# A change to a kernel

A Trainium2 kernel in raw Bass. Each change is traced through the code before it is run; then its result is given, and at the end why.

## The inputs

The reference program's inputs, by name, type and shape:

~~~text
x: float32 [16, 128, 512]
ctx_1024: float32 [16, 128, 256]
fside_BxSx2_0: float32 [16, 128, 2]
L0_xattn_Wq: float32 [512, 512]
L0_xattn_Wkv: float32 [256, 1024]
L0_xattn_Wout: float32 [512, 512]
L0_xattn_bout: float32 [512]
L0_ffn_gate_w: float32 [16, 512]
L0_ffn_bias: float32 [16]
L0_ffn_shared_w1: float32 [352, 512]
L0_ffn_shared_w3: float32 [352, 512]
L0_ffn_shared_w2: float32 [512, 352]
L0_ffn_w1: float32 [16, 352, 512]
L0_ffn_w3: float32 [16, 352, 512]
L0_ffn_w2: float32 [16, 512, 352]
~~~

## The kernel

This version passes the check below. Parts that the changes do not touch are left out, as marked.

~~~python
from contextlib import ExitStack
from math import pi
import concourse.bass as bass
from concourse import mybir
F32 = mybir.dt.float32
F16 = mybir.dt.float16
U32 = mybir.dt.uint32
I32 = mybir.dt.int32
ACT = mybir.ActivationFunctionType
ALU = mybir.AluOpType
AX_X = mybir.AxisListType.X
P = 128
B = 16
DIM, CTX_DIM = 512, 256
KC, KCC = DIM // P, CTX_DIM // P
HEADS, HD = 32, 16
PAIRS = HEADS // 2
STACK = 4 * HD
CH = 4
NCH = HEADS // CH
HALF = HEADS // 2
# ... lines 22 to 55 left out
def build(nc, x, ctxT, pos, wq, wkv, wo, bout, gateT, gbias, s13, s2, e13, e2, out):
    with ExitStack() as stack:
        def sb(name, shape, dt=F32):
            return stack.enter_context(nc.sbuf_tensor(name, shape, dt))
        def ps(name, shape, dt=F32):
            return stack.enter_context(nc.psum_tensor(name, shape, dt))
        def sem(name):
            return stack.enter_context(nc.semaphore(name))
        xn2_dram = nc.dram_tensor("xn2_dram", [T, 2 * DIM], F16, kind="Internal").ap()
        xn2T_dram = nc.dram_tensor("xn2T_dram", [T, 2 * DIM], F16, kind="Internal").ap()
        sums_dram = nc.dram_tensor("sums_dram", [HEADS, P], F32, kind="Internal").ap()
# ... lines 67 to 75 left out
        gbias_sb = sb("gbias_sb", [P, E])
        pos_sb = sb("pos_sb", [P, B, 2])
        ident = sb("ident", [P, P])
        ident16 = sb("ident16", [P, P], F16)
        before = sb("before", [P, P], F16)
        ones16 = sb("ones16", [P, P], F16)
        carrier_dve, carrier_pool = sb("carrier_dve", [P, 3]), sb("carrier_pool", [P, 2 * SUB + 1])
        minus_half = sb("minus_half", [P, 1]); eps_of = sb("eps_of", [P, 1])
        angle = sb("angle", [P, B, ROT])
        turns = sb("turns", [P, B, ROT])
        cos_t = sb("cos_t", [P, B, HD])
        sin_t = sb("sin_t", [P, B, HD])
        ctx_sb = sb("ctx_sb", [P, 2, KCC, P])
        ctx16 = sb("ctx16", [P, 2, 2, KCC, P], F16)
        stats1, mv1, rstd1 = sb("stats1", [P, 6]), sb("mv1", [P, 2]), sb("rstd1", [P, 1])
        stats2, mv2, rstd2 = sb("stats2", [P, 6]), sb("mv2", [P, 2]), sb("rstd2", [P, 1])
        xn = sb("xn", [P, DIM])
        xnT = sb("xnT", [P, 2, KC, P], F16)
        rot = sb("rot", [P, 2 * DIM])
        swp = sb("swp", [P, 2 * DIM])
        used_twice_too = sb("used_twice_too", [P, 10 * DIM])
        kT = used_twice_too[:, 4 * DIM:6 * DIM].bitcast(F16).rearrange("p (m t) -> p m t", t=P)
        qT = used_twice_too[:, 8 * DIM:10 * DIM].bitcast(F16).rearrange("p (m t) -> p m t", t=P)
        vpad = used_twice_too[:, 0:4 * DIM].rearrange("p (b h d) -> p b h d", b=2, h=HEADS)
        spread16 = sb("spread16", [2 * HEADS, CH, P], F16)
        negmax = sb("negmax", [P, 2, STACK], F16)
        negmaxT = sb("negmaxT", [P, P], F16)
# ... lines 103 to 110 stand in the diff
        xn2 = sb("xn2", [P, 2, DIM])
        xn2T = sb("xn2T", [P, 2, KC, P], F16)
        logits = sb("logits", [P, B, E])
        score = sb("score", [P, B, E])
        routing = sb("routing", [P, B, E])
        best = sb("best", [P, B, 8])
        best_at = sb("best_at", [P, B, 8], U32)
        chosen = sb("chosen", [P, B, TOPK])
        expert_no = sb("expert_no", [P, E])
        mask = sb("mask", [P, GROUPS, E])
        mask16 = sb("mask16", [P, GROUPS, E], F16)
        work = sb("work", [P, GROUPS, E])
        picked = sb("picked", [P, B, TOPK])
        pick_sum = sb("pick_sum", [P, B])
        gates = sb("gates", [P, B, TOPK])
        tiles_of = sb("tiles_of", [P, E])
        one_e = sb("one_e", [P, E])
        tiles_end = sb("tiles_end", [P, E])
        first_slot = sb("first_slot", [P, E])
        slot = sb("slot", [P, GROUPS])
        slot_tile = sb("slot_tile", [P, GROUPS])
        slot_row = sb("slot_row", [P, GROUPS])
        slot_u = sb("slot_u", [P, GROUPS], U32)
        token_no = sb("token_no", [P, GROUPS])
        row_no = sb("row_no", [P, P])
        spare_no = sb("spare_no", [P, SUBS])
        gate_hi = sb("gate_hi", [P, GROUPS], F16)
# ... lines 138 to 175 left out
        p_qk = ps("p_qk", [P, DIM])
        p_v = ps("p_v", [P, DIM])
        p_sc = [ps(f"p_sc{n}", [P, CH * P]) for n in range(4)]
        p_pv = ps("p_pv", [P, 512])
        p_xT = p_tr[:].rearrange("p c t -> p (c t)").bitcast(F16).rearrange("p (a c t) -> p a c t", a=2, t=P)
        p_neg = p_xT[:, 0, 0, :]
        p_g, p_u, p_hT = p_qk[:, 0:INNER], p_sc[3][:, 0:INNER], p_pv[:, 0:len(ICH) * P]
        p_y = p_sc
        p_rank = p_sc[2][:].rearrange("p (g e) -> p g e", e=E)
        p_total = p_v[:, 0:E]
        p_table = p_v[:, 0:2 * SUBS]
        w_o = sem("w_o"); w_hi = sem("w_hi"); w_lo = sem("w_lo"); ctx_hi = sem("ctx_hi"); ctx_lo = sem("ctx_lo"); w_q = sem("w_q"); w_kv = sem("w_kv"); w_late = sem("w_late"); w_shared = sem("w_shared")
        x_early = sem("x_early"); x_next = sem("x_next"); x_late = sem("x_late"); x_later = [sem("x_later0"), sem("x_later1")]; pos_loaded = sem("pos_loaded")
        ctx_loaded = sem("ctx_loaded")
        cleared = sem("cleared"); ident_ready = sem("ident_ready"); consts = sem("consts"); zeroed = sem("zeroed")
        trig = sem("trig"); sines = sem("sines"); rot_setup = sem("rot_setup"); tables_ready = sem("tables_ready"); w_bout = sem("w_bout");
        ln1_step = sem("ln1_step"); eps1_added = sem("eps1_added"); eps2_added = sem("eps2_added"); rstd1_ready = sem("rstd1_ready")
        xnT_done = sem("xnT_done"); xnT_hi = sem("xnT_hi"); xnT_lo = sem("xnT_lo")
        q_done = sem("q_done"); k_done = sem("k_done"); v_done = sem("v_done"); v_ready = sem("v_ready")
        turned_q, turned_k = sem("turned_q"), sem("turned_k")
        q_rot, k_rot = sem("q_rot"), sem("k_rot")
        q_hi, k_hi = sem("q_hi"), sem("k_hi")
        q_parts, k_parts = sem("q_parts"), sem("k_parts")
        bias_added = sem("bias_added")
        turning = sem("turning")
        qT_ready = [sem(f"qT_ready{g}") for g in range(2)]; kT_ready = [sem(f"kT_ready{g}") for g in range(2)]
# ... lines 202 to 208 stand in the diff
        wo_done = sem("wo_done"); ln2_step = sem("ln2_step"); rstd2_ready = sem("rstd2_ready")
        xn2T_done = sem("xn2T_done"); xn2T_ready = sem("xn2T_ready")
        xn2_hi = sem("xn2_hi"); xn2_lo = sem("xn2_lo")
        xn2_stored = sem("xn2_stored"); xn2T_stored = sem("xn2T_stored"); gate_done = sem("gate_done"); logits_kept = sem("logits_kept")
        gate_exp = sem("gate_exp"); route = sem("route"); masks_ready = sem("masks_ready")
        counted = sem("counted"); experts_known = sem("experts_known"); slots_known = sem("slots_known")
        gates_known = sem("gates_known")
        placed = sem("placed"); table_made = sem("table_made"); table_ready = sem("table_ready")
        w13_loaded = [sem(f"w13_loaded{n}") for n in range(2)]
        w2_loaded = [sem(f"w2_loaded{n}") for n in range(2)]
        from_copied = sem("from_copied"); to_copied = sem("to_copied")
        hi13 = sem("hi13"); lo13 = sem("lo13")
        hi2 = sem("hi2"); lo2 = sem("lo2")
        sems = TileSems(sem)
        out_stored = sem("out_stored"); y_added = sem("y_added")
        x_t = x.rearrange("b p d -> p b d")
        block = stack.enter_context(nc.Block())
        by_pair = vpad.rearrange("p b (m a) d -> p b m (a d)", a=2)
        v_part = bass.AP(by_pair.tensor, by_pair.offset, [by_pair.ap[0], [HEADS * 2 * HD, 2], [4 * HD, PAIRS], [2 * HD + 1, 2], [2, HD]])
        ones_part = bass.AP(by_pair.tensor, by_pair.offset + 1, [by_pair.ap[0], [4 * HD, 2 * PAIRS], [2 * HD - 1, 2], [2, HD]])
        q_part = parts[:, 0:HEADS].rearrange("p h (t u d) -> p h t u d", t=2, u=2)
        k_part = parts[:, HEADS:2 * HEADS]
        k_hi_part = bass.AP(k_part.tensor, k_part.offset, [k_part.ap[0], k_part.ap[1], [3 * HD, 2], [1, HD]])
        k_lo_part = k_part[:, :, HD:3 * HD].rearrange("p h (t d) -> p h t d", t=2)
        def twice_each(rows):
            return rows.rearrange("p (h o d) -> p h o d", o=1, d=HD).broadcast_to([P, HEADS, 2, HD])
# ... lines 235 to 238 left out
        def later(b, n):
            return not isinstance(b, int) or b >= n
        def pipeline(body, eng, first, last, loop_from, loops, ahead=()):
            def step(b, par):
                def on(d, part, *args):
                    if isinstance(b, int) and b + d == 0 and part in ahead:
                        return
                    if not isinstance(b, int) or 0 <= b + d < B:
                        part(b + d, (par + d) % 2, *args)
# ... lines 248 to 258 left out
        def pairs(body, eng, ahead=None, halves=False):
            kinds = ["shared"] * SHARED + ["routed"] * TILES + [None] * 2
            parts = [(u,) for u in range(SUB)] if halves else [()]
            def one(*args):
                for part in parts:
                    if ahead:
                        ahead(*args, *part)
                    body(*args, *part)
# ... lines 267 to 269 left out
            def one_if_used(j, *args):
                for part in parts:
                    if ahead and args[-1][2]:
                        with eng.If(count > j + (1 - SHARED)):
                            ahead(j, *args, *part)
                    body(j, *args, *part)
# ... lines 276 to 295 left out
        def _(sp):
# ... lines 297 to 304 left out
            sp.dma_start(stream[:, 1:2, :], x_t[:, 1:2, :]).then_inc(x_early, 16)
            sp.dma_start(stream[:, 2:4, :], x_t[:, 2:4, :]).then_inc(x_next, 16)
            sp.dma_start(wo_in, wo.rearrange("(c p) n -> p c n", p=P)).then_inc(w_o, 16)
            sp.dma_start(gate_sb[:], gateT.rearrange("(c p) n -> p c n", p=P)).then_inc(w_late, 16)
            sp.dma_start(gbias_sb[:], gbias.partition_broadcast(P)).then_inc(w_late, 16)
            def store_xn2(b, par):
                sp.wait_ge(xn2_lo, b + 1)
                sp.wait_ge(xn2_stored, b * 16 + 16)
                sp.dma_start(xn2_dram[bass.ds(b * P, P)], xn2_parts[:, par].rearrange("p a d -> p (a d)")).then_inc(xn2_stored, 16)
            def store_xn2T(b, par):
                sp.wait_ge(xn2T_ready, b + 1)
                if later(b, 1):
                    sp.wait_ge(xn2T_stored, b * 16)
                sp.dma_start(xn2T_dram[bass.ds(b * P, P)], xn2T[:].rearrange("p a c t -> p (a c t)")).then_inc(xn2T_stored, 16)
            def load_ctx(b, half):
                if later(b, 2):
                    sp.wait_ge(ctx_lo, b - 1)
                sp.wait_ge(ctx_loaded, b * 16)
                sp.dma_start(ctx_sb[:, half], ctxT[bass.ds(b, 1)].rearrange("o (c p) t -> p (o c) t", p=P)).then_inc(ctx_loaded, 16)
            def turn_parts(b, par, to, ready, parts_ready, at, half):
                sp.wait_ge(parts_ready, b + 1)
                if later(b, 1):
                    sp.wait_ge(shifted, b * (NCH // 2) - (2 - 2 * half))
                sp.nop().then_inc(turning, 1)
                heads = slice(at + HALF * half, at + HALF * (half + 1))
                sp.dma_start_transpose(to[:, 8 * half:8 * half + 8, :], parts[:, heads, :].rearrange("p h k -> p (h k)")).then_inc(ready[half], 16)
            def store_sums(b, par):
# ... lines 332 to 338 stand in the diff
                                 weighed[1 - e:P:2 * HD, e].rearrange("p c t -> p (c t)")).then_inc(sums_stored, 16)
            def move_values(b, par):
                if later(b, 1):
                    sp.wait_ge(attn_ready, b)
                for e in range(2):
                    sp.dma_start(values[e:P:2].rearrange("p c t -> p (c t)"), weighed[e:P:2, e].rearrange("p c t -> p (c t)")).then_inc(values_moved, 16)
            def load_sums(b, par):
# ... lines 346 to 353 stand in the diff
                turn_parts(b, par, kT, kT_ready, k_parts, HEADS, half)
            def step(b, on):
                on(1, load_ctx)
                on(-2, turn_k_parts, 1)
                on(-2, turn_q_parts, 1)
                on(-3, store_sums)
                on(-3, load_sums)
                on(-3, move_values)
                on(-6, store_xn2T)
                on(-5, store_xn2)
                on(-1, turn_k_parts, 0)
                on(-1, turn_q_parts, 0)
                if isinstance(b, int) and b == B - 1:
                    sp.wait_ge(xn2T_stored, 2 * 16)
                    sp.dma_start(out[T:T + P], stream[:, 0, :]).then_inc(out_stored, 16)
                    for n in range(2):
                        sp.dma_start(xeT[:, n].rearrange("p a c t -> p (a c t)"), xn2T_dram[n * P:(n + 1) * P]).then_inc(sems.xT_loaded[n], 16)
            pipeline(step, sp, 1, B + 5, 8, (B - 2 - 8) // 2)
            def expert_of(j, kept):
                e = sp.value_load(tile_expert_i[0:1, bass.ds(j - SHARED, 1)], min_val=0, max_val=E - 1)
                new = {"cond": sp.value_load(tile_new[0:1, bass.ds(j - SHARED, 1)], min_val=0, max_val=1)} if kept else {}
                return e, new
            def load_weights(j, par, kept):
                e, new = expert_of(j, kept)
                done = split_no(j - 2) if kept else 1
                sp.wait_ge(lo13, done * KC)
                sp.dma_start(w13[:, par], e13[bass.ds(e, 1)].rearrange("o (c p) n -> p (o c) n", p=P), **new).then_inc(w13_loaded[par], 16)
# ... lines 381 to 404 left out
        def _(pe):
# ... lines 406 to 470 left out
                if cc == 0:
                    pe.wait_ge(negT_ready, b + 1)
                elif cc >= 2:
                    pe.wait_ge(exp_ready, b * NCH + (2 * cc - 2))
                for n in range(CH):
                    for a in range(2):
                        rows = slice(a * STACK, (a + 1) * STACK)
                        pe.matmul(p_scored(2 * cc + a)[:, n * P:(n + 1) * P], kT[rows, CH * cc + n, :], qT[rows, CH * cc + n, :], start=True, stop=False)
                    for a in range(2):
                        rows, at = slice(a * STACK, (a + 1) * STACK), a * STACK + CH * cc + n
                        mm = pe.matmul(p_scored(2 * cc + a)[:, n * P:(n + 1) * P], ident16[rows, at:at + 1].broadcast_to([STACK, P]), negmaxT[rows, :], start=False, stop=True)
                mm.then_inc(shifted, 1)
            def weigh_values(b, par, i):
                if i == 0:
                    pe.wait_ge(v_ready, b + 1)
                    if later(b, 1):
                        pe.wait_ge(attn_ready, b)
                if i == 2:
                    pe.wait_ge(weighed_kept, b * 2 + 1)
                pe.wait_ge(exp_ready, b * NCH + (2 * i + 2))
                for c in (2 * i, 2 * i + 1):
                    at = c % 2 * 2 * P + i % 2 * P
                    for n in range(CH):
                        mm = pe.matmul(p_pv[2 * HD * n:2 * HD * (n + 1), at:at + P], vpad[:, par, head(c, n), :], prob[:, c % RING, n * P:(n + 1) * P],
                                       start=(c % 4 == 0), stop=(c % 4 == 3), skip_group_check=True)
                mm.then_inc(pv_done, 1)
# ... lines 497 to 503 stand in the diff
            def project_out(b, par, c):
                if c == 0:
                    pe.wait_ge(attnT_lo, b + 1)
                    if not later(b, 1):
                        pe.wait_ge(w_lo, KCC + 2 * KC)
                    last_v = B if isinstance(b, int) and b + 3 > B else b + 3
                    pe.wait_ge(v_ready, last_v)
                    if isinstance(b, int) and b + 3 > B:
                        pe.wait_ge(ln2_step, b * 4 - 3)
                mm = product(p_v[:], attnT, wo16, c, KC - 1)
                if c == KC - 1:
                    mm.then_inc(wo_done, 1)
            def xn2_transpose(b, par):
                pe.wait_ge(xn2_lo, b + 1)
                last_xn, last_neg = (min(b + 6, B), min(b + 4, B)) if isinstance(b, int) else (b + 6, b + 4)
                pe.wait_ge(xnT_lo, last_xn)
                pe.wait_ge(negT_ready, last_neg)
                if later(b, 1):
                    pe.wait_ge(logits_kept, b)
                for a in range(2):
                    for c in range(KC):
                        mm = pe.transpose(p_xT[:, a, c, :], xn2_parts[:, par, a, c * P:(c + 1) * P], ident16[:])
                mm.then_inc(xn2T_done, 1)
            def gate_logits(b, par):
                pe.wait_ge(xn2T_ready, b + 1)
                if not later(b, 1):
# ... lines 530 to 535 left out
            def step(b, on):
# ... lines 537 to 555 left out
                if isinstance(b, int) and b == B + 1:
# ... lines 557 to 569 left out
                if isinstance(b, int) and b == B + 1:
# ... lines 571 to 611 left out
            def count():
                pe.wait_ge(masks_ready, 1)
                pe.matmul(p_sc[2][:], before[:], mask16[:].rearrange("p g e -> p (g e)"), start=True, stop=False)
                for g in range(GROUPS - 1):
                    rest = GROUPS - 1 - g
                    pe.matmul(p_rank[:, g + 1:GROUPS, :], ones16[:],
                              mask16[:, g:g + 1, :].broadcast_to([P, rest, E]),
                              start=False, stop=(g == GROUPS - 2))
                for g in range(GROUPS):
                    mm = pe.matmul(p_total, ones16[:], mask16[:, g, :], start=(g == 0), stop=(g == GROUPS - 1))
# ... lines 622 to 663 left out
        def _(act):
            def xnT_copy(b, par):
# ... lines 666 to 668 left out
                act.copy(xnT[:, 0], p_tr[:]).then_inc(xnT_hi, 1)
            def v_copy(b, par):
                act.wait_ge(v_done, b + 1)
                if later(b, 2):
                    act.wait_ge(pv_done, b * 4 - 4)
                act.activation(v_part[:, par], p_v[:].rearrange("p (m a d) -> p m a d", a=2, d=HD), ACT.Copy, scale=1 / W_SCALE).then_inc(v_ready, 1)
            def q_high(b, par):
                act.wait_ge(q_rot, b + 1)
                if later(b, 1):
                    act.wait_ge(qT_ready[0], b * 16)
                    act.wait_ge(qT_ready[1], b * 16)
                act.copy(q_part[:, :, :, 0, :], twice_each(rot[:, 0:DIM])).then_inc(q_hi, 1)
            def k_high(b, par):
                act.wait_ge(k_rot, b + 1)
                if later(b, 1):
                    act.wait_ge(kT_ready[0], b * 16)
                    act.wait_ge(kT_ready[1], b * 16)
                act.copy(k_hi_part, twice_each(rot[:, DIM:2 * DIM])).then_inc(k_hi, 1)
            def exp(b, par, c):
                act.wait_ge(shifted, b * (NCH // 2) + (c // 2 + 1))
                if later(b, 1) or c >= RING:
                    act.wait_ge(pv_done, b * 4 + (c // 2 - 1))
                act.activation(prob[:, c % RING, :], p_scored(c)[:], ACT.Exp, scale=SCALE).then_inc(exp_ready, 1)
            def weighed_copy(b, par, half):
                act.wait_ge(pv_done, b * 4 + (2 * half + 2))
                if later(b, 1):
                    act.wait_ge(sums_stored, b * 32)
                    act.wait_ge(values_moved, b * 32)
                act.copy(weighed[:, :, half], p_pv[:].rearrange("p (e n) -> p e n", e=2)).then_inc(weighed_kept, 1)
            def attnT_high(b, par):
                act.wait_ge(attn_ready, b + 1)
# ... lines 700 to 705 stand in the diff
                    act.wait_ge(gate_done, b)
                    act.wait_ge(xn2T_stored, b * 16)
                act.copy(xn2T[:], p_xT).then_inc(xn2T_ready, 1)
            def xn2_high(b, par):
                act.wait_ge(ln2_step, b * 4 + 4)
                if later(b, 1):
                    act.wait_ge(xn2_stored, b * 16)
                if later(b, 2):
                    act.wait_ge(xn2T_done, b - 1)
                act.copy(xn2_parts[:, par, 0], xn2[:, par]).then_inc(xn2_hi, 1)
            def ctx_high(b, par):
                act.wait_ge(ctx_loaded, b * 16 + 16)
                if later(b, 2):
                    act.wait_ge(k_done, b - 1)
                    act.wait_ge(v_done, b - 1)
                act.copy(ctx16[:, par, 0], ctx_sb[:, par]).then_inc(ctx_hi, 1)
            def weights_high(to, rows, chunks, loaded):
                act.wait_ge(loaded, 16)
                for c in range(chunks):
                    act.activation(to[:, 0, c], rows[:, c], ACT.Copy, scale=W_SCALE).then_inc(w_hi, 1)
            def split_shared13():
                act.wait_ge(w_shared, (KC + len(ICH)) * 16)
                act.wait_ge(q_done, B)
                act.wait_ge(k_done, B)
                act.wait_ge(v_done, B)
                for c in range(KC):
                    act.activation(split["shared"][0][:, 0, c], w13[:, 0, c], ACT.Copy, scale=W_SCALE).then_inc(hi13, 1)
# ... lines 733 to 743 left out
            act.wait_ge(trig, 4)
            act.activation(sin_t[:].rearrange("p b (r two) -> p b r two", two=2)[:, :, :, 1], angle[:], ACT.Sin).then_inc(sines, 1)
            act.activation(cos_t[:].rearrange("p b (r two) -> p b r two", two=2)[:, :, :, 0], turns[:], ACT.Sin).then_inc(sines, 1)
            weights_high(wq16, wq_in, KC, w_q)
            act.dma_start(stream[:, 4:6, :], x_t[:, 4:6, :]).then_inc(x_late, 16)
            act.wait_ge(zeroed, 1)
            def step(b, on):
                on(-3, exp, 0)
                on(-3, exp, 1)
                on(-3, exp, 2)
                on(-1, xnT_copy)
                on(-3, exp, 3)
                on(-4, attnT_high)
                on(-3, exp, 4)
                on(-3, exp, 5)
                on(-3, weighed_copy, 0)
                on(-3, exp, 6)
                on(-3, exp, 7)
                on(-2, v_copy)
                on(0, ctx_high)
                on(-3, weighed_copy, 1)
                on(-1, k_high)
                if isinstance(b, int) and b == B + 2:
                    gate_act(0)
                on(-6, xn2T_copy)
                if isinstance(b, int) and b == B + 1:
                    split_shared13()
# ... lines 771 to 776 stand in the diff
                if isinstance(b, int) and 4 <= b < 4 + len(ICH):
                    i, k = ICH[b - 4]
                    act.dma_start(w2[0:k, 0, b - 4], s2[i:i + k]).then_inc(w_shared, 16)
                if isinstance(b, int) and b in (2, 3):
                    rows = slice(6, 11) if b == 2 else slice(11, B)
                    act.dma_start(stream[:, rows, :], x_t[:, rows, :]).then_inc(x_later[b - 2], 16)
                if isinstance(b, int) and b == 2:
                    weights_high(wo16, wo_in, KC, w_o)
                    act.wait_ge(w_late, 2 * 16)
                    act.activation(gate16[:, 0], gate_sb[:], ACT.Copy, scale=W_SCALE).then_inc(gate_parts, 1)
                if isinstance(b, int) and b == B + 2:
                    split_shared2()
            def xeT_copy(n, u):
                act.wait_ge(sems.xeT_done, n - (B - 1))
                act.wait_ge(sems.u_done, n - 1)
                act.copy(xeT[:, u], p_xT).then_inc(sems.xeT_ready, 1)
            def gate_act(n):
                act.wait_ge(sems.g_done, n + 1)
                if later(n, 1):
                    act.wait_ge(sems.hidden_ready, n)
                act.activation(act_g[:], p_g, ACT.Silu, scale=1 / W_SCALE).then_inc(sems.act_ready, 1)
            pipeline(step, act, 0, B + 2, 8, (B - 8) // 2, ahead=[ctx_high, xnT_copy])
            def load_rows(n, u):
                act.wait_ge(sems.u_done, n - 1)
                act.wait_ge(xn2T_stored, (n + 1) * 16)
                act.dma_start(xeT[:, u].rearrange("p a c t -> p (a c t)"), xn2T_dram[n * P:(n + 1) * P]).then_inc(sems.xT_loaded[u], 16)
            xn2T_copy(B - 3, 1)
            load_rows(2, 0)
            attnT_high(B - 1, 1)
            def hT_high(n):
# ... lines 807 to 809 left out
                act.copy(hiddenT[:, 0], p_hT.rearrange("p (c t) -> p c t", t=P)).then_inc(sems.hT_hi, 1)
            def w13_high(j, par, c):
                if c == 0:
                    if isinstance(j, int) and j == SHARED:
# ... lines 814 to 869 left out
        def _(dve):
            def ln(step, per, at, b, rows, stats, mv, rstd_ready, rstd, to, part):
                base = b * per + at
                if part == "stats":
# ... lines 874 to 877 left out
                else:
                    dve.wait_ge(rstd_ready, b + 1)
                    dve.tensor_scalar(to, rows, mv[:, 0:1], rstd[:, 0:1], ALU.subtract, ALU.mult).then_inc(step, 1)
# ... lines 881 to 901 left out
            def ln2_norm(b, par):
                if later(b, 2):
                    dve.wait_ge(xn2_lo, b - 1)
                ln(ln2_step, 4, 1, b, row(b), stats2, mv2, rstd2_ready, rstd2, xn2[:, par, :], "norm")
            def xnT_low(b, par):
                dve.wait_ge(xnT_hi, b + 1)
                dve.tensor_tensor(xnT[:, 1], p_tr[:], xnT[:, 0], ALU.subtract).then_inc(xnT_lo, 1)
            def weights_low(to, rows, chunks, before_them):
                for c in chunks:
                    dve.wait_ge(w_hi, before_them + c + 1)
                    dve.scalar_tensor_tensor(to[:, 1, c], rows[:, c], W_SCALE, to[:, 0, c], ALU.mult, ALU.subtract).then_inc(w_lo, 1)
            def residual(b, par):
                dve.wait_ge(wo_done, b + 1)
                dve.wait_ge(bias_added, b + 1)
                dve.scalar_tensor_tensor(row(b), p_v[:], 1 / W_SCALE, row(b), ALU.mult, ALU.add).then_inc(ln2_step, 1)
            def turn(rows, at, b, done, turned, kept):
# ... lines 918 to 920 left out
                cos_b = cos_t[:, bass.ds(b, 1), :].broadcast_to([P, HEADS, HD])
                dve.tensor_tensor(rot[:, at:at + DIM].rearrange("p (h d) -> p h d", d=HD), rows.rearrange("p (h d) -> p h d", d=HD), cos_b, ALU.mult).then_inc(turned, 1)
                r4 = rows.rearrange("p (h r two) -> p h r two", two=2, r=ROT)
                s4 = swp[:, at:at + DIM].rearrange("p (h r two) -> p h r two", two=2, r=ROT)
                t4 = sin_t[:, bass.ds(b, 1), :].rearrange("p o (r two) -> p o r two", two=2)
                for side in range(2):
                    dve.tensor_tensor(s4[:, :, :, side], r4[:, :, :, 1 - side], t4[:, :, :, side].broadcast_to([P, HEADS, ROT]), ALU.mult).then_inc(turned, 1)
            def q_turn(b, par):
                turn(p_qk[:], 0, b, q_done, turned_q, q_parts)
            def k_turn(b, par):
                turn(p_qk[:], DIM, b, k_done, turned_k, k_parts)
            def q_sum(b, par):
                dve.wait_ge(turned_q, b * 3 + 3)
                dve.tensor_tensor(rot[:, 0:DIM], rot[:, 0:DIM], swp[:, 0:DIM], ALU.add).then_inc(q_rot, 1)
            def q_low(b, par):
                dve.wait_ge(q_hi, b + 1)
                dve.tensor_tensor(q_part[:, :, :, 1, :], twice_each(rot[:, 0:DIM]), q_part[:, :, :, 0, :], ALU.subtract).then_inc(q_parts, 1)
            def row_max(b, par, c):
                dve.wait_ge(scored, b * (NCH // 2) + (c // 2 + 1))
                if c == 0 and later(b, 1):
                    dve.wait_ge(negT_done, b)
                at = CH * (c // 2)
                dve.tensor_reduce(negmax[:, c % 2, at:at + CH], p_scored(c)[:].rearrange("p (h t) -> p h t", t=P),
                                  AX_X, ALU.max, negate=True).then_inc(max_ready, 1)
            def neg_copy(b, par):
                dve.wait_ge(negT_done, b + 1)
                if later(b, 1):
# ... lines 948 to 963 stand in the diff
                if later(b, 1):
                    dve.wait_ge(attnT_lo, b)
                dve.tensor_tensor(attn[:], p_pv[:].rearrange("p (c t) -> p c t", t=P), values[:], ALU.mult).then_inc(attn_ready, 1)
            def w2_low(to, par, c):
                k = ICH[c][1]
                dve.scalar_tensor_tensor(to[1][0:k, 1, c], w2[0:k, par, c], W_SCALE, to[1][0:k, 0, c],
                                         ALU.mult, ALU.subtract).then_inc(lo2, 1)
            def w13_low(to, par, c):
                dve.scalar_tensor_tensor(to[0][:, 1, c], w13[:, par, c], W_SCALE, to[0][:, 0, c],
                                         ALU.mult, ALU.subtract).then_inc(lo13, 1)
            def split_shared13(chunks):
                dve.wait_ge(w_shared, (KC + len(ICH)) * 16)
                for c in chunks:
                    dve.wait_ge(hi13, c + 1)
                    w13_low(split["shared"], 0, c)
            def split_shared2():
                for c in range(len(ICH)):
                    dve.wait_ge(hi2, c + 1)
                    w2_low(split["shared"], 0, c)
            dve.memset(negmax[:], 0.0)
            dve.memset(hidden[:], 0.0)
            dve.memset(ones_part, 1 / W_SCALE).then_inc(zeroed, 1)
            dve.wait_ge(x_early, 16)
            ln1_stats(0, 0)
            ln1_norm(0, 0)
            dve.wait_ge(pos_loaded, 16)
            half = ROT // 2
            for p in range(2):
                for i in range(half):
                    last = dve.tensor_scalar(angle[:, :, p * half + i], pos_sb[:, :, p], 10000.0 ** (-i / half), None, ALU.mult)
            last.then_inc(trig, 1)
            dve.wait_ge(trig, 1)
            dve.tensor_scalar(turns[:], angle[:], 1 / (2 * pi), ROUND, ALU.mult, ALU.add).then_inc(trig, 1)
            dve.wait_ge(trig, 2)
            dve.tensor_scalar(turns[:], turns[:], -ROUND, -2 * pi, ALU.add, ALU.mult).then_inc(trig, 1)
# ... lines 999 to 1003 left out
            dve.scalar_tensor_tensor(turns[:], angle[:], -1.0, angle[:], ALU.mult, ALU.min).then_inc(rot_setup, 1)
# ... lines 1005 to 1011 left out
            dve.tensor_scalar(cos_p[:, :, :, 1], cos_p[:, :, :, 0], 1 / W_SCALE, None, ALU.mult)
            dve.tensor_scalar(sin_p[:, :, :, 0], sin_p[:, :, :, 1], -1 / W_SCALE, None, ALU.mult).then_inc(tables_ready, 1)
            dve.wait_ge(tables_ready, 1)
            dve.tensor_scalar(cos_p[:, :, :, 0], cos_p[:, :, :, 0], 1 / W_SCALE, None, ALU.mult)
            dve.tensor_scalar(sin_p[:, :, :, 1], sin_p[:, :, :, 1], 1 / W_SCALE, None, ALU.mult).then_inc(tables_ready, 1)
# ... lines 1017 to 1019 left out
            def step(b, on):
                on(-4, normalise)
                if isinstance(b, int) and b == B + 2:
# ... lines 1023 to 1033 left out
                if isinstance(b, int) and b == 1:
# ... lines 1035 to 1038 left out
                if isinstance(b, int) and b == B + 1:
# ... lines 1040 to 1046 left out
                if isinstance(b, int) and b == 2:
                    weights_low(wo16, wo_in, range(KC), KCC + KC)
                    dve.wait_ge(gate_parts, 1)
                    dve.scalar_tensor_tensor(gate16[:, 1], gate_sb[:], W_SCALE, gate16[:, 0], ALU.mult, ALU.subtract).then_inc(gate_parts, 1)
                if isinstance(b, int) and b == B + 2:
                    split_shared2()
            pipeline(step, dve, 0, B + 2, 8, (B - 8) // 2, ahead=[ln1_stats, ln1_norm, xnT_low, k_turn])
            def hidden_make(n):
# ... lines 1055 to 1058 left out
                dve.tensor_tensor(hidden[:, 0:INNER], p_u, act_g[:], ALU.mult).then_inc(sems.hidden_ready, 1)
            def hT_low(n):
                dve.wait_ge(sems.hT_hi, n + 1)
                dve.tensor_tensor(hiddenT[:, 1], p_hT.rearrange("p (c t) -> p c t", t=P), hiddenT[:, 0], ALU.subtract).then_inc(sems.hT_lo, 1)
            def y_take(n, u, j, par, kind):
                dve.wait_ge(sems.y_done, n + 1)
                if kind == "shared":
                    if not later(n, 1):
                        dve.wait_ge(out_stored, 16)
                    dve.scalar_tensor_tensor(row(n), p_y[u][:], W_SCALE ** -2, row(n), ALU.mult, ALU.add).then_inc(sems.y_ready, 1)
                else:
# ... lines 1070 to 1072 left out
                    dve.tensor_scalar(ye[:, par, u], p_y[u][:], gate_at[:, bass.ds(q, 1)], None, ALU.mult).then_inc(sems.y_ready, 1)
# ... lines 1074 to 1090 left out
            def routing_scores():
                dve.wait_ge(gate_exp, 1)
                then(dve.tensor_scalar(score[:], score[:], 1.0, None, ALU.add))
                then(dve.reciprocal(score[:], score[:]))
# ... lines 1095 to 1100 left out
            def pick():
# ... lines 1102 to 1104 left out
                then(dve.tensor_tensor(w4, m4, s4, ALU.mult))
                then(dve.tensor_reduce(picked[:], w4, AX_X, ALU.add))
                then(dve.tensor_reduce(pick_sum[:], picked[:], AX_X, ALU.add))
            def gates_make():
                then(dve.reciprocal(pick_sum[:], pick_sum[:]))
                then(dve.tensor_tensor(gates[:], picked[:], pick_sum[:].rearrange("p (b o) -> p b o", o=1).broadcast_to([P, B, TOPK]),
                                       ALU.mult))
                g = gates[:].rearrange("p b k -> p (b k)")
                then(dve.tensor_scalar(gate_hi[:], g, W_SCALE, None, ALU.mult))
                then(dve.scalar_tensor_tensor(gate_lo[:], g, W_SCALE, gate_hi[:], ALU.mult, ALU.subtract))
            def tiles_make():
                dve.wait_ge(counted, 1)
                rows = SUB * P
                then(dve.tensor_scalar(tiles_of[:], p_total, 1 / rows, (rows - 1) / rows - 0.5 + 0.5 / rows, ALU.mult, ALU.add))
                then(dve.tensor_scalar(tiles_of[:], tiles_of[:], ROUND, -ROUND, ALU.add, ALU.add))
                then(dve.tensor_tensor_scan(tiles_end[:], one_e[:], tiles_of[:], 0.0, ALU.mult, ALU.add))
                then(dve.tensor_tensor(first_slot[:], tiles_end[:], tiles_of[:], ALU.subtract))
# ... lines 1122 to 1129 left out
            def slots_make():
                then(dve.scalar_tensor_tensor(work[:], each_e(first_slot[:], GROUPS), float(SUB * P), p_rank, ALU.mult, ALU.add))
                then(dve.tensor_tensor(work[:], work[:], mask[:], ALU.mult))
                then(dve.tensor_reduce(slot[:], work[:], AX_X, ALU.add))
            def slot_parts():
                then(dve.tensor_scalar(slot_tile[:], slot[:], 1 / P, -0.5 + 0.5 / P, ALU.mult, ALU.add))
                then(dve.tensor_scalar(slot_tile[:], slot_tile[:], ROUND, -ROUND, ALU.add, ALU.add))
                then(dve.scalar_tensor_tensor(slot_row[:], slot_tile[:], float(-P), slot[:], ALU.mult, ALU.add))
# ... lines 1138 to 1143 left out
            def numbers_of():
                then(dve.tensor_tensor(number_at[:, :, 0, :], in_sub[:], each_sub(token_no), ALU.mult))
            def gates_of(part):
                to, of = ((number_at[:, :, 1, :], gate_hi), (gate_lo_at, gate_lo))[part]
                then(dve.tensor_tensor(to, in_sub[:], each_sub(of), ALU.mult))
                if part == 1:
                    dve.nop().then_inc(placed, 1)
            def tables():
                dve.wait_ge(table_made, 1)
                then(dve.tensor_scalar(gate_at[:], p_table[:, SUBS:2 * SUBS], W_SCALE ** -3, None, ALU.mult))
                then(dve.scalar_tensor_tensor(token_at[:], p_table[:, 0:SUBS], 0.0, spare_no[:], ALU.is_equal, ALU.mult))
# ... lines 1155 to 1169 left out
            def beside(n, part):
                for do, *args in routing_work.get((n, part), ()):
# ... lines 1172 to 1202 left out
        def _(pool):
# ... lines 1204 to 1212 left out
            def ctx_low(b, par):
                pool.wait_ge(ctx_hi, b + 1)
                pool.tensor_tensor(ctx16[:, par, 1], ctx_sb[:, par], ctx16[:, par, 0], ALU.subtract).then_inc(ctx_lo, 1)
# ... lines 1216 to 1229 left out
            pool.memset(ones16[:], 1.0).then_inc(cleared, 1)
# ... lines 1231 to 1236 left out
            pool.iota(spare_no[:], [[0, SUBS]], base=0, channel_multiplier=1, allow_small_or_imprecise_dtypes=True).then_inc(cleared, 1)
            pool.wait_ge(cleared, 15)
            pool.affine_select(out=before[:], in_=before[:], compare_op=ALU.is_gt, fill=0.0, base=0,
                               pattern=[[1, P]], channel_multiplier=-1).then_inc(cleared, 1)
            def spread_make(part):
                for i in range(CH):
                    to = spread16[:, i, :].rearrange("p (n d e) -> p n d e", d=HD, e=2)
                    pool.affine_select(out=to, in_=to, compare_op=ALU.not_equal, fill=1 / W_SCALE, base=-i - part * HEADS,
                                       pattern=[[-4, 4], [0, HD], [-HEADS // 2, 2]], channel_multiplier=1).then_inc(cleared, 1)
                pool.wait_ge(cleared, 20 + 4 * part)
            def row(b):
                return stream[:, bass.ds(b, 1), :].rearrange("p o d -> p (o d)")
            def bias_add(b, par):
                if not later(b, 1):
                    pool.wait_ge(w_bout, 16)
                pool.wait_ge(ln1_step, b * 3 + 3)
                pool.tensor_tensor(row(b), row(b), bout_sb[:], ALU.add).then_inc(bias_added, 1)
            def q_low(b, par):
                pool.wait_ge(q_hi, b + 1)
                pool.tensor_tensor(q_part[:, :, :, 1, :], twice_each(rot[:, 0:DIM]), q_part[:, :, :, 0, :], ALU.subtract).then_inc(q_parts, 1)
            def k_low(b, par):
                pool.wait_ge(k_hi, b + 1)
                pool.tensor_tensor(k_lo_part, twice_each(rot[:, DIM:2 * DIM]), k_hi_part, ALU.subtract).then_inc(k_parts, 1)
            def q_sum(b, par):
                pool.wait_ge(turned_q, b * 3 + 3)
                pool.tensor_tensor(rot[:, 0:DIM], rot[:, 0:DIM], swp[:, 0:DIM], ALU.add).then_inc(q_rot, 1)
# ... lines 1263 to 1268 stand in the diff
            def xn2_low(b, par):
                pool.wait_ge(xn2_hi, b + 1)
                pool.tensor_tensor(xn2_parts[:, par, 1], xn2[:, par], xn2_parts[:, par, 0], ALU.subtract).then_inc(xn2_lo, 1)
            def step(b, on):
                on(-2, k_low)
# ... lines 1274 to 1279 stand in the diff
                on(-5, rstd2_make)
                on(0, ctx_low)
                on(-2, bias_add)
                if isinstance(b, int) and b in (1, 2):
                    spread_make(b - 1)
                if isinstance(b, int) and b == 2:
                    pool.nop().then_inc(consts, 1)
            pipeline(step, pool, 0, B + 5, 8, (B - 8) // 2, ahead=[rstd1_make, ctx_low, q_sum, q_low])
            def gather(j, par, u):
                q = (j - SHARED) * SUB + u
                pool.tensor_copy(from_at[:, par, u:u + 1], from_rows[:, bass.ds(q, 1)]).then_inc(from_copied, 1)
                pool.wait_ge(from_copied, q + 1)
                if later(j, SHARED + 1):
                    pool.wait_ge(sems.xeT_done, (j - SHARED) * SUB + (u - 1))
                pool.tensor_tensor(carrier_pool[:, u:u + 1], minus_half[:], minus_half[:], ALU.mult)
                pool.indirect_dma_start(out=xe[:, u].rearrange("p a d -> p (a d)"), out_offset=None, in_=xn2_dram,
                                        in_offset=bass.IndirectOffsetOnAxis(ap=from_at[:, par, u:u + 1], axis=0)).then_inc(sems.xe_gathered[u], 16)
            def ahead(j, par, kinds, u):
                if kinds[0] == "routed" and kinds[2]:
                    gather(j + 2, par, u)
            def add_rows(j, par, u):
                q = (j - SHARED) * SUB + u
                pool.tensor_copy(to_at[:, par, u:u + 1], to_rows[:, bass.ds(q, 1)]).then_inc(to_copied, 1)
                pool.wait_ge(to_copied, q + 1)
                pool.wait_ge(sems.y_ready, j * SUB + (u + 1))
                if u or later(j, SHARED + 1):
                    pool.wait_ge(y_added, q * 16)
                pool.tensor_tensor(carrier_pool[:, SUB + u:SUB + u + 1], minus_half[:], minus_half[:], ALU.mult)
# ... lines 1308 to 1324 left out
            pool.tensor_tensor(carrier_pool[:, 2 * SUB:2 * SUB + 1], minus_half[:], minus_half[:], ALU.mult)
# ... lines 1326 to 1350 left out
~~~

## The check

Each version is built for the chip and then run in the instruction-level simulator with its race detector on. The run must end, and the outputs must be finite and agree with the reference within bounds. A version can fail by a data race, a semaphore race, a deadlock, NaN or inf, wrong values, a read of memory that it has not written, or a refusal by the build. The simulator fills memory that was never written with NaN and refuses most reads of bytes that still belong to an earlier tile.

## Change 1, to the kernel above

~~~diff
--- before.py
+++ after.py
@@ -103,8 +103,8 @@
         prob = sb("prob", [P, RING, CH * P])
         weighed = sb("weighed", [P, 2, 2, 2 * P])
         values = sb("values", [P, CH, P])
-        sums = sb("sums", [HEADS, P])
-        recip = sb("recip", [HEADS, P])
+        sums = sb("sums", [2 * HEADS, P])
+        recip = sb("recip", [2 * HEADS, P])
         recip16 = sb("recip16", [2 * HEADS, P], F16)
         attn = sb("attn", [P, CH, P])
         attnT = sb("attnT", [P, 2, KC, P], F16)
@@ -202,7 +202,7 @@
         scored = sem("scored"); max_ready = sem("max_ready")
         negT_done = sem("negT_done"); negT_ready = sem("negT_ready")
         shifted = sem("shifted"); exp_ready = sem("exp_ready")
-        pv_done = sem("pv_done"); weighed_kept = sem("weighed_kept"); recip_step = sem("recip_step")
+        pv_done = sem("pv_done"); weighed_kept = sem("weighed_kept"); recip_made = sem("recip_made"); recip_hi = sem("recip_hi"); recip_lo = sem("recip_lo")
         values_moved = sem("values_moved"); sums_stored = sem("sums_stored"); sums_loaded = sem("sums_loaded")
         spread_done = sem("spread_done"); attn_ready = sem("attn_ready")
         attnT_hi = sem("attnT_hi"); attnT_lo = sem("attnT_lo"); gate_parts = sem("gate_parts")
@@ -332,7 +332,7 @@
                 sp.wait_ge(weighed_kept, b * 2 + 2)
                 sp.nop().then_inc(turning, 1)
                 if later(b, 1):
-                    sp.wait_ge(sums_loaded, b * 16)
+                    sp.wait_ge(sums_loaded, b * 32)
                     sp.nop().then_inc(turning, 1)
                 for e in range(2):
                     sp.dma_start(sums_dram[e * HALF:(e + 1) * HALF].rearrange("(n c) t -> n (c t)", n=CH),
@@ -346,8 +346,9 @@
                 sp.wait_ge(sums_stored, b * 32 + 32)
                 sp.nop().then_inc(turning, 1)
                 if later(b, 1):
-                    sp.wait_ge(recip_step, b * 3 - 2)
-                sp.dma_start(sums[:], sums_dram).then_inc(sums_loaded, 16)
+                    sp.wait_ge(recip_made, b)
+                for part in range(2):
+                    sp.dma_start(sums[part * HEADS:(part + 1) * HEADS], sums_dram).then_inc(sums_loaded, 16)
             def turn_q_parts(b, par, half):
                 turn_parts(b, par, qT, qT_ready, q_parts, 0, half)
             def turn_k_parts(b, par, half):
@@ -497,7 +498,7 @@
             def spread_recip(b, par):
                 if not later(b, 1):
                     pe.wait_ge(consts, 1)
-                pe.wait_ge(recip_step, b * 3 + 3)
+                pe.wait_ge(recip_lo, b + 1)
                 for i in range(CH):
                     mm = pe.matmul(p_pv[:, i * P:(i + 1) * P], spread16[:, i, :], recip16[:], start=(i == 0), stop=(i == CH - 1), skip_group_check=True)
                 mm.then_inc(spread_done, 1)
@@ -700,6 +701,11 @@
                 if later(b, 1):
                     act.wait_ge(wo_done, b)
                 act.copy(attnT[:, 0], attn[:]).then_inc(attnT_hi, 1)
+            def recip_high(b, par):
+                act.wait_ge(recip_made, b + 1)
+                if later(b, 1):
+                    act.wait_ge(spread_done, b)
+                act.copy(recip16[:], recip[:]).then_inc(recip_hi, 1)
             def xn2T_copy(b, par):
                 act.wait_ge(xn2T_done, b + 1)
                 if later(b, 1):
@@ -771,6 +777,7 @@
                 on(-6, keep_logits)
                 on(-5, xn2_high)
                 on(-1, q_high)
+                on(-3, recip_high)
                 if isinstance(b, int) and 4 <= b < 4 + KC:
                     act.wait_ge(w_lo, KCC + 2 * KC)
                     act.dma_start(w13[:, 0, b - 4], s13[(b - 4) * P:(b - 3) * P]).then_inc(w_shared, 16)
@@ -948,16 +955,10 @@
                     dve.wait_ge(shifted, b * (NCH // 2))
                 dve.tensor_copy(negmaxT[:], p_neg).then_inc(negT_ready, 1)
             def sums_invert(b, par):
-                dve.wait_ge(sums_loaded, b * 16 + 16)
-                dve.reciprocal(recip[:], sums[:]).then_inc(recip_step, 1)
-                dve.wait_ge(recip_step, b * 3 + 1)
-                if later(b, 1):
-                    dve.wait_ge(spread_done, b)
-                if not later(b, 1):
-                    dve.wait_ge(consts, 1)
-                dve.tensor_tensor(recip16[0:HEADS], recip[:], ones16[0:HEADS, :], ALU.mult).then_inc(recip_step, 1)
-                dve.wait_ge(recip_step, b * 3 + 2)
-                dve.tensor_tensor(recip16[HEADS:2 * HEADS], recip[:], recip16[0:HEADS], ALU.subtract).then_inc(recip_step, 1)
+                dve.wait_ge(sums_loaded, b * 32 + 32)
+                if later(b, 1):
+                    dve.wait_ge(recip_lo, b)
+                dve.reciprocal(recip[:], sums[:]).then_inc(recip_made, 1)
             def normalise(b, par):
                 dve.wait_ge(values_moved, b * 32 + 32)
                 dve.wait_ge(spread_done, b + 1)
@@ -1263,6 +1264,11 @@
             def k_sum(b, par):
                 pool.wait_ge(turned_k, b * 3 + 3)
                 pool.tensor_tensor(rot[:, DIM:2 * DIM], rot[:, DIM:2 * DIM], swp[:, DIM:2 * DIM], ALU.add).then_inc(k_rot, 1)
+            def recip_low(b, par):
+                pool.wait_ge(q_parts, min(b + 3, B) if isinstance(b, int) else b + 3)
+                pool.wait_ge(recip_hi, b + 1)
+                pool.tensor_tensor(recip16[HEADS:2 * HEADS], recip[HEADS:2 * HEADS], recip16[HEADS:2 * HEADS], ALU.subtract).then_inc(recip_lo, 1)
+                pool.wait_ge(recip_lo, b + 1)
             def attnT_low(b, par):
                 pool.wait_ge(attnT_hi, b + 1)
                 pool.tensor_tensor(attnT[:, 1], attn[:], attnT[:, 0], ALU.subtract).then_inc(attnT_lo, 1)
@@ -1274,6 +1280,7 @@
                 on(-2, q_sum)
                 on(-6, xn2_low)
                 on(-2, q_low)
+                on(-4, recip_low)
                 on(-1, k_sum)
                 on(-4, attnT_low)
                 on(0, rstd1_make)
~~~

### Trace

1. Hunks in order.
- H1: `sums`, `recip` grow from [32, 128] to [64, 128] fp32 in SBUF.
- H2: `recip_step` gives way to `recip_made`, `recip_hi`, `recip_lo`.
- H3: `store_sums` waits `sums_loaded` at `b * 32` instead of `b * 16`.
- H4: `load_sums` waits `recip_made >= b` and issues two DMAs of `sums_dram` into `sums[0:32]` and `sums[32:64]`, 16 each on `sums_loaded`.
- H5: `spread_recip` (PE) waits `recip_lo >= b + 1`.
- H6: new `recip_high` (ACT) copies `recip` to `recip16` [64, 128] F16.
- H7: `on(-3, recip_high)` after `q_high` in ACT's step.
- H8: `sums_invert` (DVE) keeps only the reciprocal; the waits on `spread_done`, `consts` and `recip_step` go.
- H9: new `recip_low` (Pool) rewrites `recip16[32:64]`.
- H10: `on(-4, recip_low)` after `q_low` in Pool's step.

2. Space and legality. A row of `sums` stays 512 bytes per partition; only the partition count grows. Two semaphores are added net; the total cannot be formed with `TileSems` left out. `recip_low` has three SBUF operands, all at partitions 32 to 63, so the inputs start on the same partition and Pool touches no PSUM. Mixed fp32 and F16 operands are float dtypes that the elementwise path computes in fp32. No printed operand gives the build a ground for refusal.

3. Values. Both halves of `sums` hold the same 32 rows, so `recip[32:64]` equals `recip[0:32]`. After the ACT copy both halves of `recip16` hold hi = f16(recip). Pool writes recip − hi into rows 32 to 63, the old low part. The old hi was `recip * ones16`, the same rounding. Every byte of `sums`, `recip`, `recip16` is written before its first read: DMA, then reciprocal over 64 partitions, then copy over 64 partitions.

4. `sums_loaded`. Can tile b+1's increments fill tile b's wait? DVE waits `b * 32 + 32`: 32, 64, …, 512 for b = 15. Loads of tile b+1 are issued after `sp.wait_ge(recip_made, b + 1)`, which the reciprocal of tile b raises after passing its own wait. The Trainium skill, DMA: Bandwidth & Descriptors, warns that two DMAs in flight on one semaphore can meet a partial count early; here no wait asks for an odd multiple of 16, so each wait needs both loads. `store_sums(b)` waits `b * 32`, all loads of tile b−1, before `sums_dram` is overwritten, and tile b's loads come later on SP.

5. `sums` and `recip`. Overwrite of `sums` by load b follows `recip_made >= b`, the reciprocal of b−1. Overwrite of `recip` by reciprocal b follows `dve.wait_ge(recip_lo, b)`. That covers Pool's read of tile b−1, and through `pool.wait_ge(recip_hi, b + 1)` the ACT read as well. Both hazards close.

6. `recip16`. ACT's write of tile b waits `spread_done >= b`, the PE matmuls of tile b−1, which waited `recip_lo >= b`; so Pool's write and PE's read of b−1 precede it. Pool's in-place update waits `recip_hi`; PE's read waits `recip_lo >= b + 1`. The removed `consts` wait guarded `ones16`, which `sums_invert` no longer reads; PE keeps its own `consts` wait for `spread16`.

7. Pool neighbours. `recip_low(b)` runs in step s = b + 4, after `q_low(s − 2)` = tile b+2, which brings `q_parts` to b+3. The wait `b + 3` matches. For b = 13, 14, 15 the wait is min(16, 17, 18 with 16) = 16; Pool's loop covers steps 8 to 15, so b = 4 to 11 is symbolic and the tail is integer. The trailing `recip_lo` wait fences `k_sum`.

8. Does every tile get a `recip_high`? ACT runs `pipeline(step, act, 0, B + 2, ...)`. Whether `last` is inclusive is decided in lines 248 to 258, left out, but the printed step fixes it: `exp` at `on(-3, ...)` for tile 15 needs step 18 = B + 2, and `b == B + 2` branches exist there. `attnT_high` at −4 covers tile 14 in step 18 and tile 15 by hand, consistent. So `recip_high` covers tiles 0 to 15 in steps 3 to 18. Pool runs to B + 5, so `recip_low(15)` in step 19 is reached.

9. Deadlock over `consts`? `recip_low(0)` sits in Pool step 4; `consts` rises in step 2. No cycle.

10. Does ACT now block work that DVE needs? `recip_high(b)` ends ACT step b+3 and needs reciprocal b. That needs `load_sums(b)` in SP step b+3, after `weighed_copy(b, 1)` (earlier in the same ACT step) and after `turn_q_parts(b+1, 1)`, which waits `shifted >= (b+1)*4`, tile b's, complete before `exp` 7. It also needs DVE to reach `sums_invert(b)`, whose position is in lines 1023 to 1046, left out. The printed order bounds it: `normalise(b)` opens DVE step b+4 and waits `spread_done >= b + 1`, so `sums_invert(b)` lies no later than step b+3. If DVE items of that step depend only on ACT items up to `q_high(b+2)`, nothing is blocked; the unseen lines decide the remainder.

11. Does Pool block what PE needs before `spread_recip(b)`? `recip_low(b)` is in Pool step b+4 behind `k_low(b+2)`, `q_sum(b+2)`, `xn2_low(b−2)`, `q_low(b+2)`. `k_low(b+2)` needs `k_high(b+2)`, ACT step b+3, before `recip_high(b)`. `q_low(b+2)` needs `q_high(b+2)`, also ACT step b+3 by `on(-1, q_high)`, which waits `q_rot >= b + 3`, raised by `q_sum(b+2)` in Pool step b+4. ACT step b+3 thus pairs with Pool step b+4: `q_sum`, then `q_high`, `recip_high`, then `q_low`, `recip_low`. `xn2_low(b−2)` needs `xn2_high(b−2)`, ACT step b+3 by −5, before `q_high`. All these producers precede `recip_high(b)` on ACT, so the chain is acyclic. `k_sum(b+3)`, now behind `recip_low(b)`, feeds `k_high(b+3)` in ACT step b+4, after `recip_high(b)`.

12. First tile. `recip_high(0)` in ACT step 3 waits only `recip_made >= 1`; `sums_invert(0)` waits only 32 on `sums_loaded`; SP step 3 issues both loads after `sums_stored >= 32`. `recip_low(0)` waits `q_parts >= 3`, raised by `q_low` of tiles 0, 1, 2. Last tile: `recip_high(15)` in step 18 precedes `split_shared2` and the hand-placed `attnT_high(B - 1, 1)`, which needs `normalise(15)` and therefore `recip_low(15)` in Pool step 19, behind `xn2_low(13)`, fed by `xn2_high(13)` in ACT step 18. That closes.

13. `sums_loaded` increments against SP's own wait. `sp.wait_ge(sums_loaded, b * 32)` in `store_sums(b)` precedes tile b's loads on the same queue, and DVE's wait for `b * 32` precedes them through `recip_made >= b`. No increment crosses a waited value unordered.

14. Weighing. No printed line yields a race, an unwritten read, wrong values or an illegal operand. The remaining exposure is a wait cycle through the omitted PE and DVE step orders, since `spread_recip(b)` now depends on Pool step b+4; the printed offsets give none. The riskiest new access is ACT's overwrite of `recip16` against PE's read and Pool's write of the previous tile, closed by `act.wait_ge(spread_done, b)`. The forecast is a pass.

Verdict before the run: it passes the check (chance of passing: 73 in 100).

### Result

The version failed with a data race.

~~~text
RaceCondition: Serialization hazard (Pool instruction with Q7 core 2 reading SBUF partitions 32-47 then Pool instruction with Q7 core 0 reading SBUF partitions 32-47): the earlier instruction is Pool instruction #223 and engine Pool is only synchronized with Pool instructions through #221 when the current instruction issues; two Q7 cores both reading, or both writing, the same 16 SBUF partitions at the same time can corrupt data and hang the Pool engine (seen on trn2 hardware). Make the Pool engine wait for the earlier instruction's completion before it issues the current one.
Earlier instruction:
I-8698 :  PL TensorTensor wait:S[xn2_hi]>=13 out=[dt.float16@xn2_parts_set+512:[[2048, 128], [1, 512]]] in=[dt.float32@xn2_set:[[1024, 128], [1, 512]], dt.float16@xn2_parts_set:[[2048, 128], [1, 512]]] op=AluOpType.subtract  update:S[xn2_lo]++1
Current instruction:
I-8701 :  PL TensorTensor wait:S[recip_hi]>=15 out=[dt.float16@recip16_set+4096:[[128, 32], [1, 128]]] in=[dt.float32@recip_set+4096:[[128, 32], [1, 128]], dt.float16@recip16_set+4096:[[128, 32], [1, 128]]] op=AluOpType.subtract  update:S[recip_lo]++1
~~~

## Trying a fix

The message sets `xn2_low` #223 (`xn2_hi` >= 13, so tile 12) against the current `recip_low` (`recip_hi` >= 15, so tile 14). Both run in Pool step 18. Pool counts its cores from the operand's start partition: core 0 of `recip_low` reads partitions 32 to 47, which core 2 of `xn2_low` may still be reading. Up to tile 13, `q_parts >= b + 3` waits for that step's `q_low`, issued after `xn2_low`. For tile 14, `min(b + 3, B)` stays at 16, reached in step 17, and step 18 has no `q_low`; the wait fences nothing new. Tile 15 repeats the slip with `xn2_low(13)`. `recip_hi` comes from ACT. The clamped line of `recip_low` set it off. A repair must wait for `xn2_low(b - 2)`: `xn2_lo >= b - 1`, from tile 2. Inside `recip_low` it covers both tail tiles without narrowing the operand.

~~~diff
--- before.py
+++ after.py
@@ -1267,4 +1267,6 @@
             def recip_low(b, par):
                 pool.wait_ge(q_parts, min(b + 3, B) if isinstance(b, int) else b + 3)
+                if later(b, 2):
+                    pool.wait_ge(xn2_lo, b - 1)
                 pool.wait_ge(recip_hi, b + 1)
                 pool.tensor_tensor(recip16[HEADS:2 * HEADS], recip[HEADS:2 * HEADS], recip16[HEADS:2 * HEADS], ALU.subtract).then_inc(recip_lo, 1)
~~~

For tiles 14 and 15 the new wait asks for 13 and 14 on `xn2_lo`, exactly the counts after `xn2_low` of tiles 12 and 13, the last Pool compute before `recip_low`. Earlier tiles keep the `q_parts` wait. The awaited increment always comes from an instruction already issued on Pool, so no new cycle arises, and no space is used. What remains is a fault in the tail that the first message hid, perhaps in the omitted PE or DVE order. Chance of passing: 86 in 100.

The patched version passed the check.

The pass confirms the missing fence: tiles 14 and 15 now wait for `xn2_low(12)` and `xn2_low(13)`, a real ordering (the patched version was not run on a chip). For tiles 2 to 13 the line adds nothing, since `q_parts >= b + 3` already waits for the later `q_low`. Given up is the tail overlap of `recip_low` with `xn2_low`. The run showed no second fault; no other printed place needs mending.

## Why change 1 failed

The rule comes from the message: two Q7 cores must not both read, or both write, the same 16 SBUF partitions at once, whether or not the operands share a tensor. The Trainium skill, GPSIMD Engine Reference, agrees that consecutive Pool instructions are no barrier between cores. Before the change, the low part of `recip16` was made on DVE, so `xn2_low` needed no such fence. The message reports corruption and hangs seen on trn2.

The trace in hindsight. Step 7 reached the place and stopped: "For b = 13, 14, 15 the wait is min(16, 17, 18 with 16) = 16". It compared the count with what `q_low` supplies, but did not ask why `recip_low`, which never touches `parts`, waits on `q_parts`. That wait and the trailing `recip_lo` wait are fences around a Pool instruction that starts at partition 32.

Listing Pool step 18 from the printed offsets would have shown that `k_low`, `q_sum` and `q_low` drop out. Step 12 saw "`recip_low(15)` in Pool step 19, behind `xn2_low(13)`", the same gap, but tested it only for deadlock.

Step 2 treated the start at partition 32 as a matter of legality alone. Step 14's "No printed line yields a race" is false. Its "The remaining exposure is a wait cycle" and its choice of ACT's overwrite of `recip16` as the riskiest new access are false too: the exposed access was Pool's own read in `recip_low`. The semaphore counts of steps 4 to 6 hold on recount.

To carry over. When an added Pool instruction starts at another partition than the Pool instructions around it and is fenced by a wait on a neighbour's semaphore, list the Pool instructions of the last pipeline steps. A count capped with `min` may already be met once that neighbour drops out, leaving unwaited an earlier Pool instruction in which another core works on the same partitions.
